# A change to a kernel

A Trainium2 kernel in raw Bass. Each change is traced through the code before it is run; then its result is given, and at the end why.

## The inputs

From the reference program:

~~~python
kernel_name = 'mk_flamingo_gated_d2_seqx_r4_2cb2d4'
~~~

The reference program's inputs, by name, type and shape:

~~~text
x: float32 [4, 512, 512]
ctx_512: float32 [4, 512, 128]
g_xattn: float32 [2]
g_ffn: float32 [2]
L0_xattn_W_k: float32 [128, 128]
L0_xattn_b_k: float32 [128]
L0_xattn_ln_gamma: float32 [512]
L0_xattn_ln_beta: float32 [512]
L0_ffn_w1: float32 [2048, 512]
L0_ffn_b1: float32 [2048]
L0_ffn_ln_g: float32 [2048]
L0_ffn_ln_b: float32 [2048]
L0_ffn_w2: float32 [512, 2048]
L0_ffn_b2: float32 [512]
L1_xattn_q_norm_w: float32 [512]
L1_xattn_k_norm_w: float32 [128]
L1_xattn_w_out: float32 [512, 512]
L1_ffn_gate_w: float32 [2816, 512]
L1_ffn_down_w: float32 [512, 1408]
L1_ffn_gate_norm_w: float32 [512]
L1_ffn_down_norm_w: float32 [1408]
~~~

## The kernel

This version passes the check below. Parts that the changes do not touch are left out, as marked.

~~~python
import concourse.bass as bass
from concourse import mybir
from contextlib import ExitStack
P = 128
W_CHUNKS = 8
LIFT = 256.0
BATCH, SEQ, DIM = 4, 512, 512
TILES = SEQ // P
CH = DIM // P
CTX = 128
INNER = 2048
IC = INNER // P
INTER = 1408
NC1 = INTER // P
HEADS, KV_HEADS = 16, 4
GROUP = HEADS // KV_HEADS
HD = DIM // HEADS
# ... lines 18 to 35 left out
        at = self.base + self.k
# ... lines 37 to 120 left out
        at = n % 4
# ... lines 122 to 141 left out
        at = 2 * p % 4
# ... lines 143 to 163 left out
class GateInputs:
# ... lines 165 to 185 left out
    def setup(self, pool):
# ... lines 187 to 227 left out
        at = self.xn[:, n % self.SLOTS, :]
        self.nc.scalar.activation(at, at, ACT.Copy, scale=self.qs[:, n:n + 1], bias=MAGIC + LIFT).then_inc(self.rounded, 1)
class Preparation:
    SPLITS = 3
    AUG = SPLITS * HD
    TURNED = 2
    EPS = 1e-5
    def __init__(self, nc, sb, sem, where, g):
# ... lines 236 to 248 left out
        width = TILES * HEADS * self.AUG
        self.qaug = parts[:, 0:width].rearrange("p (t h a) -> p t h a", t=TILES, h=HEADS)
        self.rest = parts[:, width + TILES * KV_HEADS * self.AUG:].bitcast(fp32)
        self.kaug = parts[:, width:width + TILES * KV_HEADS * self.AUG].rearrange("p (t h a) -> p t h a", t=TILES, h=KV_HEADS)
# ... lines 253 to 834 left out
def ffn0(nc, a, ph, sb, ps, sem, g):
# ... lines 836 to 844 left out
    END = TOTAL - 2
# ... lines 846 to 866 left out
    vec_loaded, setup, xqT_ready = s("vec_loaded"), s("setup"), s("xqT_ready")
# ... lines 868 to 877 left out
    with nc.Block() as block:
# ... lines 879 to 891 left out
        def _(dve):
# ... lines 893 to 926 left out
                dve.wait_ge(step, last)
                nc.vector.reciprocal(qs2[:, c], m2[:, c]).then_inc(qs2_ready, 1)
            def integers(n):
                if not valid(n):
                    return
                dve.wait_ge(qs2_ready, n + 1)
                nc.vector.tensor_scalar(h[:, n % HS, :], h2[:, n % H2S, :], qs2[:, n:n + 1], MAGIC + LIFT,
                                        ALU.mult, ALU.add).then_inc(rounded, 1)
            def second_half(n):
                if not valid(n):
                    return
                dve.wait_ge(q2t_done, 2 * n + 2)
                if n >= 2:
                    dve.wait_ge(y_done, n - 1)
                nc.vector.tensor_scalar(q2T[:, n % 2, IC // 2:, :].rearrange("p c n -> p (c n)"), t2_ps[1][:].bitcast(int16),
                                        -LIFT, None, ALU.add).then_inc(second_turned, 1)
            def residual(n):
                if not valid(n):
                    return
                x = xs[:, n, :]
                dve.wait_ge(dq2_ready, n + 1)
                dve.wait_ge(y_done, n + 1)
                nc.vector.scalar_tensor_tensor(out=x, in0=y_ps[:], scalar=dq2[:, n:n + 1], in1=x,
                                               op0=ALU.mult, op1=ALU.add).then_inc(y_read, 1)
            nc.vector.tensor_scalar(scale2[:], w0_scale[:, 1:2], gate4[:, 2:3], None, ALU.mult).then_inc(setup, 1)
            clip(4)
            store(4)
            for k in (6, 5, 7):
                clip(k)
                store(k)
            dve.wait_ge(g["vec0_loaded"], 16)
            nc.vector.tensor_scalar(b2g[:], b2g[:], gate4[:, 2:3], None, ALU.mult).then_inc(setup, 1)
            dve.wait_ge(vec_loaded, 32)
            for p in range(PAIRS - 1):
                n = 2 * p
                entry.centred(dve, p + 2)
                sloped(n)
                residual(n - 2)
                affine(n)
                largest(n)
                integers(n)
                entry.quantised(dve, p + 2)
                sloped(n + 1)
                second_half(n - 1)
                affine(n + 1)
                if 4 <= p < 7:
                    prep.weighted(dve, 0, p - 4)
                largest(n + 1)
                integers(n + 1)
                residual(n - 1)
                second_half(n)
                if p == 2:
                    dve.wait_ge(const_loaded, 112)
                    prep.keys_squared(dve, 0)
                if p == 3:
                    prep.keys_scaled(dve, 0)
                    dve.wait_ge(x_ready, TILES)
                    for i in range(TILES):
                        prep.statistics(dve, 0, i)
                    prep.statistics_end(dve, 0)
                if p == 6:
                    prep.weighted(dve, 0, 3)
            sloped(END)
            residual(END - 2)
# ... lines 991 to 998 stand in the diff
            largest(END + 1)
            integers(END + 1)
            residual(END)
            dve.wait_ge(up_done, 2 * TOTAL)
            prep.key_parts(dve, 0)
            second_half(END + 1)
            for i in range(TILES):
                prep.query_parts(dve, 0, i)
            residual(END + 1)
        @block.gpsimd
        def _(pool):
            small = entry.chain
            def scale(k):
                nc.gpsimd.tensor_scalar(h[:, 1 + k - CH, :], h[:, 1 + k - CH, :], winv[:, 1:2], MAGIC,
                                        ALU.mult, ALU.add).then_inc(chunk_stage[k], 1)
            def deviation(n):
                if not valid(n):
                    return
                c = slice(n, n + 1)
                pool.wait_ge(css_ready, n + 1)
                last = small.mark(nc.gpsimd.tensor_scalar(va[:, c], css[:, c], 1.0 / INNER, EPS, ALU.mult, ALU.add))
                pool.wait_ge(pstep, last)
                nc.gpsimd.tensor_tensor(rstd[:, c], va[:, c], minus_half[:, 0:1], ALU.pow).then_inc(rstd_ready, 1)
            def output_scale(n):
                if not valid(n):
                    return
                c = slice(n, n + 1)
                pool.wait_ge(ssq_ready, n + 1)
                last = small.mark(nc.gpsimd.tensor_scalar(ra[:, c], ssq[:, c], 1.0 / INNER, EPS, ALU.mult, ALU.add))
                pool.wait_ge(pstep, last)
                last = small.mark(nc.gpsimd.tensor_tensor(r2[:, c], ra[:, c], minus_half[:, 0:1], ALU.pow))
                pool.wait_ge(pstep, last)
                pool.wait_ge(qs2_ready, n + 1)
                nc.gpsimd.tensor_scalar(dq2[:, c], m2[:, c], r2[:, c], scale2[:], ALU.mult, ALU.mult).then_inc(dq2_ready, 1)
            def output_bias(n):
                if not valid(n):
                    return
                x = xs[:, n, :]
                pool.wait_ge(y_read, n + 1)
                nc.gpsimd.tensor_tensor(x, x, b2g[:], ALU.add).then_inc(x_ready, 1)
            scale(6)
            scale(7)
            pool.wait_ge(setup, 2)
            for p in range(PAIRS - 1):
                n = 2 * p
                deviation(n)
                entry.scale(pool, p + 2)
                output_scale(n - 1)
                output_bias(n - 2)
                if p == 3:
                    prep.keys_scale(pool, 0)
                deviation(n + 1)
                if p == 4:
                    for i in range(TILES):
                        prep.turn_keys(pool, 0, i)
                    prep.keys_turned(pool, 0)
                    prep.queries_scale(pool, 0)
                if 4 <= p < 7:
                    prep.turn_queries(pool, 0, p - 4)
                entry.terms(pool, p + 2)
                output_bias(n - 1)
                output_scale(n)
            deviation(END)
# ... lines 1062 to 1069 stand in the diff
            output_bias(END + 1)
            pool.wait_ge(x_ready, TOTAL)
        @block.scalar
        def _(act):
            def gather(n):
                if not valid(n):
                    return
                act.wait_ge(xqt_done, n + 1)
                if n >= 4:
                    act.wait_ge(up_done, 2 * (n - 3))
                nc.scalar.activation(xqT[:, n % 4, :, :].rearrange("p c n -> p (c n)"), t1_ps[:], ACT.Copy).then_inc(xqT_ready, 1)
            def silu(n, k):
                if not valid(n):
                    return
                if n >= HS and k == 0:
                    act.wait_ge(q2t_done, 2 * (n - HS + 1))
                if 1 <= n < HS and k == 0:
                    act.wait_ge(chunk_stage[CH + n - 1], 3)
                act.wait_ge(up_done, 2 * n + k + 1)
                nc.scalar.activation(h[:, n % HS, k * HALF:(k + 1) * HALF], up_ps[k][:], ACT.Silu,
                                     scale=dq1[:, n:n + 1]).then_inc(silu_done, 1)
            def gelu(n):
                if not valid(n):
                    return
                act.wait_ge(silu_done, 2 * n + 2)
                nc.scalar.activation(h[:, n % HS, :], h[:, n % HS, :], ACT.Gelu, accum_out=hsum[:, n:n + 1]).then_inc(gelu_done, 1)
                act.wait_ge(gelu_done, n + 1)
                nc.scalar.activation(nmu[:, n:n + 1], hsum[:, n:n + 1], ACT.Copy, scale=-1.0 / INNER).then_inc(nmu_ready, 1)
            def spread(n):
                if not valid(n):
                    return
                act.wait_ge(nmu_ready, n + 1)
                if n >= 1:
                    act.wait_ge(css_ready, n)
                nc.scalar.activation(junk1[:], h[:, n % HS, :], ACT.Square, bias=nmu[:, n:n + 1],
                                     accum_out=css[:, n:n + 1]).then_inc(css_ready, 1)
            def squares(n):
                if not valid(n):
                    return
                act.wait_ge(h2_ready, n + 1)
                if n >= 1:
                    act.wait_ge(ssq_ready, n)
                nc.scalar.activation(junk2[:], h2[:, n % H2S, :], ACT.Square, accum_out=ssq[:, n:n + 1]).then_inc(ssq_ready, 1)
            def first_half(n):
                if not valid(n):
                    return
                act.wait_ge(q2t_done, 2 * n + 1)
                if n >= 2:
                    act.wait_ge(y_done, n - 1)
                nc.scalar.activation(q2T[:, n % 2, 0:IC // 2, :].rearrange("p c n -> p (c n)"), t2_ps[0][:].bitcast(int16),
                                     ACT.Copy, bias=-LIFT).then_inc(first_turned, 1)
            def scale(k):
                nc.scalar.activation(h[:, 1 + k - CH, :], h[:, 1 + k - CH, :], ACT.Copy, scale=winv[:, 1:2],
                                     bias=MAGIC).then_inc(chunk_stage[k], 1)
            gather(0)
            gather(1)
            scale(5)
            for p in range(PAIRS - 1):
                n = 2 * p
                silu(n, 0)
                silu(n, 1)
                gelu(n)
                squares(n - 2)
                first_half(n - 2)
                spread(n)
                silu(n + 1, 0)
                squares(n - 1)
                gather(n + 2)
                silu(n + 1, 1)
                gelu(n + 1)
                spread(n + 1)
                first_half(n - 1)
                gather(n + 3)
            silu(END, 0)
            silu(END, 1)
            gelu(END)
            squares(END - 2)
            first_half(END - 2)
            spread(END)
            silu(END + 1, 0)
            squares(END - 1)
            silu(END + 1, 1)
            first_half(END - 1)
# ... lines 1153 to 1167 stand in the diff
                if not valid(n):
                    return
                pe.wait_ge(entry.terms_ready, n + 1)
                if n >= 1:
                    pe.wait_ge(xqT_ready, n)
                for c in range(CH + 1):
                    last = nc.tensor.transpose(t1_ps[:, c * P:(c + 1) * P], xq[:, n % 4, c * P:(c + 1) * P], ident_b[:])
                last.then_inc(xqt_done, 1)
            def up(n, k):
                if not valid(n):
                    return
                if k == 0:
                    pe.wait_ge(xqT_ready, n + 1)
                if n >= 1:
                    pe.wait_ge(silu_done, 2 * n + k - 1)
                for m in range(2):
                    at = k * HALF + m * DIM
                    for c in range(CH):
                        nc.tensor.matmul(up_ps[k][:, m * DIM:(m + 1) * DIM], xqT[:, n % 4, c, :],
                                         w1q[:, c, at:at + DIM], start=(c == 0), stop=False)
                    last = nc.tensor.matmul(up_ps[k][:, m * DIM:(m + 1) * DIM], xqT[:, n % 4, CH, :],
                                            b1x[:, at:at + DIM], start=False, stop=True)
                last.then_inc(up_done, 1)
            def turn_hidden(n, k):
                if not valid(n):
                    return
                if k == 0:
                    pe.wait_ge(rounded, n + 1)
                low = h[:, n % HS, :].bitcast(bf16).rearrange("p (n s) -> p n s", s=2)[:, :, 0]
                if n >= 1:
                    pe.wait_ge((first_turned, second_turned)[k], n)
                for c in range(IC // 2):
                    at = k * HALF + c * P
                    last = nc.tensor.transpose(t2_ps[k][:, c * P:(c + 1) * P], low[:, at:at + P], ident_b[:])
                last.then_inc(q2t_done, 1)
            def down(n, k):
                if not valid(n):
                    return
                if k == 0 and n >= 1:
                    pe.wait_ge(y_read, n)
                if n == 0:
                    for c in range(2 * k, 2 * k + 2):
                        pe.wait_ge(chunk_stage[CH + c], 3)
                pe.wait_ge((first_turned, second_turned)[k], n + 1)
                for c in range(k * IC // 2, (k + 1) * IC // 2):
                    last = nc.tensor.matmul(y_ps[:], q2T[:, n % 2, c, :], w2q[:, c, :], start=(c == 0), stop=(c == IC - 1))
                if k == 1:
                    last.then_inc(y_done, 1)
            pe.wait_ge(g["b1x_loaded"], 16 * 9)
            turn_inputs(0)
            turn_inputs(1)
            up(0, 0)
            up(0, 1)
            for p in range(PAIRS - 1):
                n = 2 * p
                up(n + 1, 0)
                turn_hidden(n - 2, 0)
                turn_hidden(n - 2, 1)
                up(n + 1, 1)
                down(n - 2, 0)
                turn_hidden(n - 1, 0)
                down(n - 2, 1)
                turn_inputs(n + 2)
                turn_inputs(n + 3)
# ... lines 1232 to 1254 left out
def xattn1(nc, a, ph, sb, ps, sem, g):
# ... lines 1256 to 1263 left out
    AUG, FULL = 3 * HD, 3 * HD + 2
    ONE_PAIR = (1.0 + 15.0 / 8192.0) / 128.0
# ... lines 1266 to 1290 left out
    kT = t("kT", [P, 2, KV_HEADS, SEQ], fp16)
# ... lines 1292 to 1297 left out
    stage = t("stage", [P, STAGES, ROOM])
    wabs, wtot, winv = t("wabs", [P, NP]), t("wtot", [P, 2]), t("winv", [P, 2])
    s_ps = [ps(f"c_s{k}", [P, SEQ], where=ph) for k in range(2)]
    e_ps = [ps(f"c_e{k}", [P, SEQ], where=ph) for k in range(3)]
    av_ps, y_ps = ps("c_av", [P, SEQ], where=ph), ps("c_y", [P, SEQ], where=ph)
    tr_ps = ps("c_tr", [P, 2 * SEQ], fp16, ph)
    row_ps = [bank[:].bitcast(fp16) for bank in e_ps]
    den_ps = tr_ps[:].bitcast(fp32)
    out_ps = [y_ps[:], den_ps, y_ps[:], den_ps]
    def turned_to(what, b):
        kind, at = what
        return kT[0:AUG, b % 2, 2 * at:2 * at + 2, :] if kind == "keys" else qaT[0:AUG, 2 * at:2 * at + 2, :]
    def heads_of(bank):
        return bank[0:AUG, :].rearrange("p (h n) -> p h n", h=2)
    wo_loaded, kctx_loaded, values_loaded = s("wo_loaded"), s("kctx_loaded"), s("values_loaded")
    setup, psetup, step = s("setup"), s("pool_setup"), s("dve_step")
    early_done, early_read = s("early_done"), s("early_read")
    tr_done, tr_read = s("tr_done"), s("tr_read")
    s_done, max_ready, nparts_ready = s("s_done"), s("max_ready"), s("nparts_ready")
    e_done, e_read, psum_ready = s("e_done"), s("e_read"), s("psum_ready")
    av_done, av_read, den_done, rden_ready, expanded, attn_ready = (
        s("av_done"), s("av_read"), s("den_done"), s("rden_ready"), s("expanded"), s("attn_ready"))
    y_done, y_read = s("y_done"), s("y_read")
    w_loaded = [s(f"w_loaded{k}") for k in range(STAGES)]
    wabs_ready, wtot_ready, wtot_done, w_scale_ready, winv_ready = (
        s("wabs_ready"), s("wtot_ready"), s("wtot_done"), s("w_scale_ready"), s("winv_ready"))
    scaled_ready, clipped, w_ready = s("w_scaled"), s("w_clipped"), s("w_ready")
    def region(slot, k):
        return probs[:, slot, START[k]:START[k] + GROUP * WIDTH[k]].rearrange("p (n q) -> p n q", n=GROUP)
    def group(u):
        return u // PER, u % PER
    def stage_of(m):
        return stage[:, m % STAGES, 0:PIECES[m % NP][3]]
    def target(k):
        kind, c, h, n = PIECES[k]
        if kind == "gate":
            return gateq[:, c, h * INTER:(h + 1) * INTER]
        return downq[:, c:h, :].rearrange("p c n -> p (c n)")
    KEYS_OUT, HEADS_OUT = (24, 26), (35, 38, 40, 45, 48, 51, 60, 63)
    SUM_END = 82
    FILLS = sorted([(SPAN * (b - 1) + at, b, ("keys", k)) for b in range(BATCH) for k, at in enumerate(KEYS_OUT)]
                   + [(SPAN * (b - 1) + at, b, ("heads", k)) for b in range(BATCH) for k, at in enumerate(HEADS_OUT)],
                   key=lambda f: f[0])
    TURN_AT = [f[0] for f in FILLS]
    TURNS = [f[1:] for f in FILLS]
    EARLY = sum(at < 0 for at in TURN_AT)
    END = UNITS + LAG + PER + 20
    INPUTS_AT = UNITS + LAG - 2
    EXP_FILL, ROWS_FILL = {}, {}
    for u in range(END):
        if 0 <= u - LAG < UNITS:
            EXP_FILL[u - LAG] = len(EXP_FILL) + len(ROWS_FILL)
        for k in range(2):
            if u >= ROWS_AT[k] and (u - ROWS_AT[k]) % PER == 0 and (u - ROWS_AT[k]) // PER < GROUPS:
                ROWS_FILL[(u - ROWS_AT[k]) // PER, k] = len(EXP_FILL) + len(ROWS_FILL)
    def exp_of(G, r):
        return EXP_FILL[G * PER + r] + 1
    def later(k):
        return k - EARLY + 1
    def TURNED_FOR(G):
        b, grp = G // KV_HEADS, G % KV_HEADS
        return later(max(k for k, f in enumerate(TURNS) if f[0] == b and f[1] in (("keys", grp // 2), ("heads", 2 * grp + 1))))
    def TURNS_BEFORE(b):
        return later(max(k for k, f in enumerate(TURNS) if f[0] == b - 1))
    def KEYS_BEFORE(b):
# ... lines 1363 to 1369 stand in the diff
        def _(sp):
            view = a["ctx"].rearrange("b (t p) d -> p b t d", p=P)
            gate = a["gateT"].rearrange("(c p) n -> p c n", p=P)
            down = a["downT"].rearrange("(c p) n -> p c n", p=P)
            def load_piece(m):
                kind, c, h, n = PIECES[m % NP]
                if STAGES <= m < NP + STAGES:
                    sp.wait_ge(wabs_ready, m - STAGES + 1)
                elif m >= NP + STAGES:
                    sp.wait_ge(w_ready, m - STAGES - NP + 1)
                if kind == "gate":
                    sp.dma_start(stage_of(m), gate[:, c, h * INTER:(h + 1) * INTER]).then_inc(w_loaded[m % STAGES], 16)
                else:
                    sp.dma_start(stage_of(m).rearrange("p (c n) -> p c n", n=DIM), down[:, c:h, :]).then_inc(w_loaded[m % STAGES], 16)
            def load_keys(b):
                sp.wait_ge(xk_ready, b)
                sp.dma_start(kctx[:], view[:, b]).then_inc(kctx_loaded, 16)
            def load_values(b):
                if b >= 2:
                    sp.wait_ge(av_done, (b - 1) * KV_HEADS)
                sp.dma_start(values[b % 2][:], view[:, b]).then_inc(values_loaded, 16)
            sp.dma_start(woT[:], a["w_outT"].rearrange("(c p) n -> p c n", p=P)).then_inc(wo_loaded, 16)
            load_values(1)
            load_keys(1)
            for m in range(4):
                load_piece(m)
            load_keys(2)
            for m in range(4, NP - 1):
                load_piece(m)
            load_keys(3)
            load_piece(NP - 1)
            load_piece(NP)
            load_values(2)
            for m in range(NP + 1, NP + 6):
                load_piece(m)
            load_values(3)
            for m in range(NP + 6, 2 * NP):
                load_piece(m)
            sp.dma_start(g["gw"][:], a["gate_w"].rearrange("(o n) -> o n", o=1).broadcast_to([P, DIM])).then_inc(g["vec1_loaded"], 16)
        KEYS, KEYS_SCALED, KEYS_TURNED, KEYS_SPLIT = 2, 5, 8, 18
        STATS = 9
        TURN, EACH, SPLIT = 16, 2, 4
        def at_batch(u, offset):
            b = (u - offset) // SPAN
            return b if (u - offset) % SPAN == 0 else None
        @block.gpsimd
        def _(pool):
            def summed(G):
                slot = G % 2
                pool.wait_ge(e_read, exp_of(G, 7))
                if G:
                    pool.wait_ge(den_done, G)
                nc.gpsimd.tensor_tensor(psum[:], region(slot, 0)[:, :, P:], region(slot, 1), ALU.add).then_inc(psum_ready, 1)
            def prepare(b, u):
                if u == KEYS:
                    prep.keys_scale(pool, b)
                if u == STATS:
                    prep.queries_scale(pool, b)
                if KEYS_TURNED <= u < KEYS_TURNED + TILES:
                    prep.turn_keys(pool, b, u - KEYS_TURNED)
                if u == KEYS_TURNED + TILES:
                    prep.keys_turned(pool, b)
# ... lines 1432 to 1439 stand in the diff
                b = u // SPAN + 1
                if b < BATCH:
                    prepare(b, u % SPAN)
                G, r = group(u - LAG - 7)
                if r == 0 and 0 <= G < GROUPS:
                    summed(G)
                if u == INPUTS_AT:
                    pool.wait_ge(w_scale_ready, 2)
                    inputs.setup(pool)
                if INPUTS_AT < u <= INPUTS_AT + 2:
                    inputs.scales(pool, u - INPUTS_AT - 1)
        @block.vector
        def _(dve):
            small = Tally(step)
            def prepare(b, u):
                if u == KEYS:
                    dve.wait_ge(kctx_loaded, 16 * b)
                    prep.keys_squared(dve, b)
                if u == KEYS_SCALED:
                    prep.keys_scaled(dve, b)
                if STATS - TILES <= u < STATS:
                    prep.statistics(dve, b, u - STATS + TILES)
                if u == STATS:
                    prep.statistics_end(dve, b)
                if u == KEYS_SPLIT:
                    dve.wait_ge(*KEYS_BEFORE(b))
                    prep.key_parts(dve, b)
                for i in range(TILES):
                    if u == TURN + EACH * i:
                        prep.weighted(dve, b, i)
                    if u == TURN + EACH * i + SPLIT:
                        prep.query_parts(dve, b, i)
            def early_out(k):
                b, what = TURNS[k]
                dve.wait_ge(early_done, k + 1)
                nc.vector.tensor_copy(turned_to(what, b), heads_of(early_ps[k])).then_inc(early_read, 1)
            def choices():
                for i in range(TILES):
                    nc.vector.tensor_copy(chosen[:, i, :].rearrange("p (n d) -> p n d", d=HD),
                                          ident[:].rearrange("p (n c) -> p n c", c=HD)[:, :, i:i + 1].broadcast_to([P, GROUP, HD])
                                          ).then_inc(setup, 1)
            def maximum(u):
                G, r = group(u)
                i, n, heads = QUERY_UNITS[r]
                dve.wait_ge(s_done, u + 1)
                nc.vector.tensor_reduce(nmax[:, G % 2, i, n:n + heads],
                                        s_ps[u % 2][:, 0:heads * (i + 1) * P].rearrange("p (n k) -> p n k", n=heads),
                                        axis=AX, op=ALU.max, negate=True).then_inc(max_ready, 1)
            def row_parts(G):
                dve.wait_ge(max_ready, (G + 1) * PER)
                if G >= 2:
                    dve.wait_ge(e_done, ROWS_FILL[G - 2, 1] + 1)
                last = small.mark(nc.vector.tensor_copy(nparts[:, G % 2, :, :, 0], nmax[:, G % 2, :, :]))
                dve.wait_ge(step, last)
                nc.vector.tensor_tensor(nparts[:, G % 2, :, :, 1], nmax[:, G % 2, :, :], nparts[:, G % 2, :, :, 0],
                                        ALU.subtract).then_inc(nparts_ready, 1)
            def inverse_sums(G):
                dve.wait_ge(den_done, G + 1)
                if G:
                    dve.wait_ge(expanded, G)
                nc.vector.reciprocal(rden[:], den_ps[:, 0:P]).then_inc(rden_ready, 1)
            def attended(G):
                dve.wait_ge(av_read, G + 1)
                dve.wait_ge(expanded, G + 1)
                out = attnT[:, G % KV_HEADS, :]
                nc.vector.tensor_tensor(out, out, y_ps[:], ALU.mult).then_inc(attn_ready, 1)
            def residual(b, i):
                n = b * TILES + i
                x = xs[:, n, :]
                dve.wait_ge(y_done, n + 1)
                nc.vector.scalar_tensor_tensor(out=x, in0=out_ps[i], scalar=gate4[:, 1:2], in1=x,
                                               op0=ALU.mult, op1=ALU.add).then_inc(y_read, 1)
            def clip(q):
                chunk = stage_of(NP + q)
                dve.wait_ge(scaled_ready, q + 1)
                nc.vector.tensor_scalar(chunk, chunk, MAGIC + 1.0, MAGIC - 1.0, ALU.min, ALU.max).then_inc(clipped, 1)
            def weight_scales():
                dve.wait_ge(wabs_ready, NP)
                nc.vector.tensor_reduce(wtot[:, 0:1], wabs[:, 0:GATES], axis=AX, op=ALU.add).then_inc(wtot_ready, 1)
                nc.vector.tensor_reduce(wtot[:, 1:2], wabs[:, GATES:], axis=AX, op=ALU.add).then_inc(wtot_ready, 1)
            def weight_inverses():
                dve.wait_ge(wtot_done, 1)
                nc.vector.tensor_scalar(w1_scale[:, 0:1], den_ps[:, 0:1], 1.0 / (2 * INTER * DIM), 1e-5,
                                        ALU.mult, ALU.max).then_inc(w_scale_ready, 1)
                nc.vector.tensor_scalar(w1_scale[:, 1:2], den_ps[:, 1:2], 1.0 / (INTER * DIM), 1e-5,
                                        ALU.mult, ALU.max).then_inc(w_scale_ready, 1)
# ... lines 1526 to 1536 stand in the diff
                if u % PER == PER - 1 and u < UNITS:
                    row_parts(u // PER)
                G, r = group(u - TOTALLED - 1)
                if r == 0 and 0 <= G < GROUPS:
                    inverse_sums(G)
                G, r = group(u - EXPANDED - 1)
                if r == 0 and 0 <= G < GROUPS:
                    attended(G)
                for i in range(TILES):
                    H, r = group(u - PROJECTED - i - 1)
                    if r == 0 and H % KV_HEADS == KV_HEADS - 1 and 0 <= H < GROUPS:
                        residual(H // KV_HEADS, i)
                b = u // SPAN + 1
                if b < BATCH:
                    prepare(b, u % SPAN)
                if u == SUM_END:
                    weight_scales()
                if u == SUM_END + 2:
                    weight_inverses()
                q, r = (u - QUANT_AT) // QUANT_EVERY, (u - QUANT_AT) % QUANT_EVERY
                if r == 1 and 0 <= q < NP:
                    clip(q)
                if u == INPUTS_AT:
                    dve.wait_ge(y_read, 2)
                    dve.wait_ge(g["vec1_loaded"], 16)
                if INPUTS_AT <= u < INPUTS_AT + 2:
                    inputs.weighted(dve, u - INPUTS_AT)
                    inputs.largest(dve, u - INPUTS_AT)
        @block.scalar
        def _(act):
            def early_out(k):
                b, what = TURNS[k]
                act.wait_ge(early_done, k + 1)
                nc.scalar.activation(turned_to(what, b), heads_of(early_ps[k]), ACT.Copy).then_inc(early_read, 1)
            def turned_out(k):
                b, what = TURNS[k]
                act.wait_ge(tr_done, later(k))
                nc.scalar.activation(turned_to(what, b), heads_of(tr_ps[:]), ACT.Copy).then_inc(tr_read, 1)
            def rows_out(G, k):
                fill = ROWS_FILL[G, k]
                act.wait_ge(e_done, fill + 1)
                h = G % KV_HEADS * GROUP + 2 * k
                nc.scalar.activation(qaT[AUG:FULL, h:h + 2, :], row_ps[fill % 3][AUG:FULL, :].rearrange("p (h n) -> p h n", h=2),
                                     ACT.Copy).then_inc(e_read, 1)
            def exponentials(u):
                G, r = group(u)
                k, n, heads = KEY_UNITS[r]
                if r == 0 and G >= 2:
                    act.wait_ge(av_done, G - 1)
                    act.wait_ge(den_done, G - 1)
                fill = EXP_FILL[u]
                act.wait_ge(e_done, fill + 1)
                width = heads * WIDTH[k]
                at = START[k] + n * WIDTH[k]
                nc.scalar.activation(probs[:, G % 2, at:at + width], e_ps[fill % 3][:, 0:width], ACT.Exp).then_inc(e_read, 1)
            def weighed_out(G):
                act.wait_ge(av_done, G + 1)
                if G >= KV_HEADS:
                    act.wait_ge(y_done, G // KV_HEADS * TILES)
                nc.scalar.activation(attnT[:, G % KV_HEADS, :], av_ps[:], ACT.Copy).then_inc(av_read, 1)
            def magnitudes(m):
                act.wait_ge(w_loaded[m % STAGES], 16 * (m // STAGES + 1))
                nc.scalar.activation(target(m), stage_of(m), ACT.Abs, accum_out=wabs[:, m:m + 1]).then_inc(wabs_ready, 1)
            def scale_piece(q):
# ... lines 1601 to 1608 left out
            for k in range(EARLY):
                if EARLY_BY[k] == "act":
# ... lines 1611 to 1644 left out
        def _(pe):
# ... lines 1646 to 1650 left out
            def turn(k):
# ... lines 1652 to 1664 left out
                for m, part in enumerate(blocks):
                    last = nc.tensor.transpose(bank[0:AUG, m * P:(m + 1) * P], part, ident_h[:])
                last.then_inc(done, 1)
            def scores(u):
# ... lines 1669 to 1676 left out
                for m in range(heads):
                    nc.tensor.matmul(s_ps[u % 2][:, m * width:(m + 1) * width],
                                     qaT[0:AUG, grp * GROUP + n + m, i * P:(i + 1) * P],
                                     kT[0:AUG, b % 2, grp, 0:width], start=True, stop=False)
# ... lines 1681 to 1683 left out
            def rows(G, k):
# ... lines 1685 to 1689 left out
                for m in range(2):
                    for i in range(TILES):
                        at = m * SEQ + i * P
                        last = nc.tensor.transpose(row_ps[fill % 3][AUG:FULL, at:at + P], nparts[:, G % 2, i, 2 * k + m, :], ident_h[:])
                last.then_inc(e_done, 1)
            def shifted(u):
                G, r = group(u)
                b, grp = G // KV_HEADS, G % KV_HEADS
                k, n, heads = KEY_UNITS[r]
                fill = EXP_FILL[u]
                if r == 0:
                    pe.wait_ge(e_read, ROWS_FILL[G, 1] + 1)
                if fill >= 3:
                    pe.wait_ge(e_read, fill - 2)
                width = WIDTH[k]
                h = grp * GROUP + n
                for m in range(heads):
                    nc.tensor.matmul(e_ps[fill % 3][:, m * width:(m + 1) * width], kT[0:FULL, b % 2, grp, k * P:(k + 1) * P],
                                     qaT[0:FULL, h + m, k * P:], start=True, stop=False)
                    last = nc.tensor.matmul(e_ps[fill % 3][:, m * width:m * width + P], mask[:], ident_b[:],
                                            start=False, stop=True)
                last.then_inc(e_done, 1)
            def weigh(G, k):
                b, grp = G // KV_HEADS, G % KV_HEADS
                if k == 0:
                    if G:
                        pe.wait_ge(av_read, G)
                    if b and grp == 0:
                        pe.wait_ge(values_loaded, 16 * b)
                pe.wait_ge(e_read, exp_of(G, (3, 7, 9, 10)[k]))
                for n in range(GROUP):
                    last = nc.tensor.matmul(av_ps[n * HD:(n + 1) * HD, k * P:], values[b % 2][:, k, grp * HD:(grp + 1) * HD],
                                            region(G % 2, k)[:, n, :], start=(k == 0), stop=(k == TILES - 1))
                if k == TILES - 1:
                    last.then_inc(av_done, 1)
            def total(G):
                take("tr", rden_ready, G + 1)
                pe.wait_ge(psum_ready, G + 1)
                pe.wait_ge(e_read, exp_of(G, PER - 1))
                parts = [region(G % 2, 0)[:, :, 0:P]] + [psum[:, :, i * P:(i + 1) * P] for i in range(TILES - 1)]
                parts = [(i, part) for i, part in enumerate(parts)] + [
                    (i, region(G % 2, k)[:, :, (i - k) * P:(i - k + 1) * P]) for k in (2, 3) for i in range(k, TILES)]
                for m, (i, part) in enumerate(parts):
                    for n in range(GROUP):
                        last = nc.tensor.matmul(den_ps[n * HD:(n + 1) * HD, 0:P], pattern[:, i, :], part[:, n, :],
                                                start=(m == 0), stop=(m == len(parts) - 1))
                last.then_inc(den_done, 1)
            def expand(G):
                take("y", attn_ready, G + 1)
                pe.wait_ge(rden_ready, G + 1)
                for i in range(TILES):
                    last = nc.tensor.matmul(y_ps[:, i * P:(i + 1) * P], chosen[:, i, :], rden[:], start=True, stop=True)
                last.then_inc(expanded, 1)
            def project(b, i):
                if i == 0:
                    pe.wait_ge(attn_ready, (b + 1) * KV_HEADS)
                take(("y", "tr")[i % 2], y_read, b * TILES + i + 1)
                for c in range(CH):
                    last = nc.tensor.matmul(out_ps[i], attnT[:, c, i * P:(i + 1) * P], woT[:, c, :],
                                            start=(c == 0), stop=(c == CH - 1))
                last.then_inc(y_done, 1)
            for k in range(EARLY):
                turn(k)
            pe.wait_ge(early_read, EARLY)
            pe.wait_ge(setup, 1)
            for u in range(END):
# ... lines 1756 to 1766 stand in the diff
                    shifted(u - LAG)
                for k in range(2):
                    G, r = group(u - ROWS_AT[k])
                    if r == 0 and 0 <= G < GROUPS:
                        rows(G, k)
                for k in range(EARLY, len(TURNS)):
                    if TURN_AT[k] == u:
                        turn(k)
                for k in range(TILES):
                    G, r = group(u - WEIGHED - k)
                    if r == 0 and 0 <= G < GROUPS:
                        weigh(G, k)
                G, r = group(u - TOTALLED)
                if r == 0 and 0 <= G < GROUPS:
                    total(G)
                G, r = group(u - EXPANDED)
                if r == 0 and 0 <= G < GROUPS:
                    expand(G)
                for i in range(TILES):
                    G, r = group(u - PROJECTED - i)
                    if r == 0 and G % KV_HEADS == KV_HEADS - 1 and 0 <= G < GROUPS:
                        project(G // KV_HEADS, i)
                if u == SUM_END + 1:
                    pe.wait_ge(wtot_ready, 2)
                    take("tr", w_scale_ready, 2)
                    nc.tensor.matmul(den_ps[:, 0:2], ones[:], wtot[:], start=True, stop=True).then_inc(wtot_done, 1)
def ffn1(nc, a, ph, sb, ps, sem, g):
    EPS = 1e-5
    xs, ident_b, gate4, minus_half, out_view = g["xs"], g["ident_b"], g["gate4"], g["minus_half"], g["out_view"]
    gateq, downq, w1_scale, inputs = g["gateq"], g["downq"], g["w1_scale"], g["inputs"]
    WIDTHS = (DIM, DIM, INTER - 2 * DIM)
    STARTS = (0, DIM, 2 * DIM)
    PARTS = len(WIDTHS)
    HALVES = ((0, 6), (6, NC1))
    TOTAL = BATCH * TILES
    def t(name, shape, dt=fp32):
        return sb("d_" + name, shape, dt, ph)
    def s(name):
        return sem("d_" + name, ph)
    dw = g["dw"]
    scale2 = t("scale2", [P, 1])
    xqT = t("xqT", [P, 2, CH, P], bf16)
    sg = t("sg", [P, 2, DIM])
    h, u = t("h", [P, 2, INTER]), t("u", [P, 3, INTER])
    junk = t("junk", [P, INTER], bf16)
    ssq, ra, r2 = t("ssq", [P, TOTAL]), t("ra", [P, TOTAL]), t("r2", [P, TOTAL])
    mx, e, inv, qs, dq = t("mx", [P, TOTAL]), t("e", [P, TOTAL]), t("inv", [P, TOTAL]), t("qs", [P, TOTAL]), t("dq", [P, TOTAL])
    q2T = t("q2T", [P, 2, NC1, P], bf16)
    gu_ps = [ps(f"d_gu{k}", [P, 2, DIM], where=ph) for k in range(2)]
    t1_ps = ps("d_t1", [P, DIM], bf16, ph)
    t2_ps = [ps(f"d_t2{k}", [P, 2 * DIM], bf16, ph) for k in range(2)]
    y_ps = ps("d_y", [P, DIM], where=ph)
    dw_loaded, pstep, scale_ready = s("dw_loaded"), s("pool_step"), s("scale_ready")
    xqT_ready, gu_done, sg_ready, h_ready = s("xqT_ready"), s("gu_done"), s("sg_ready"), s("h_ready")
    ssq_ready, u_ready, mx_ready, qs_ready, rounded = s("ssq_ready"), s("u_ready"), s("mx_ready"), s("qs_ready"), s("rounded")
    q2t_done, q2T_ready = s("q2t_done"), s("q2T_ready")
    y_done, x_ready, stored = s("y_done"), s("x_ready"), s("stored")
    def valid(n):
        return 0 <= n < TOTAL
    def low(rows):
        return rows.bitcast(bf16).rearrange("p (n s) -> p n s", s=2)[:, :, 0]
    with nc.Block() as block:
        @block.sync
        def _(sp):
# ... lines 1831 to 2051 left out
~~~

## The check

Each version is built for the chip and then run in the instruction-level simulator with its race detector on. The run must end, and the outputs must be finite and agree with the reference within bounds. A version can fail by a data race, a semaphore race, a deadlock, NaN or inf, wrong values, a read of memory that it has not written, or a refusal by the build. The simulator fills memory that was never written with NaN and refuses most reads of bytes that still belong to an earlier tile. The race detector takes semaphore waits and drains, with what follows from them, as order. Queue order serves between TensorE's matmuls and transposes, except in the row-tile case below; on another engine it does not order a compute instruction's write after an earlier compute instruction's read, whatever the distance. It also counts as data races, when nothing orders them, two engines on one PSUM bank and 32-partition quadrant, reads included; two matmuls from different row tiles of one tiling mode into one bank and quadrant; and two Pool instructions in which different Q7 cores both read or both write the same 16 partitions, the cores being counted from each operand's start partition. A wait on an engine's compute instruction covers its earlier compute instructions. Most reads of SBUF or PSUM bytes last written under another tensor's name are refused, padding included.

## Change 1, to the kernel above

~~~diff
--- before.py
+++ after.py
@@ -991,8 +991,8 @@
             affine(END)
             largest(END)
             integers(END)
+            second_half(END - 1)
             sloped(END + 1)
-            second_half(END - 1)
             affine(END + 1)
             residual(END - 1)
             second_half(END)
@@ -1062,8 +1062,8 @@
             output_scale(END - 1)
             output_bias(END - 2)
             deviation(END + 1)
+            output_scale(END)
             prep.turn_queries(pool, 0, TILES - 1)
-            output_scale(END)
             output_bias(END - 1)
             output_scale(END + 1)
             output_bias(END)
@@ -1153,15 +1153,15 @@
             gelu(END + 1)
             spread(END + 1)
             squares(END)
+            first_half(END)
             act.wait_ge(up_done, 2 * TOTAL)
             prep.keys_again(act, 0)
             prep.query_heads(act, 0, 0)
             prep.query_heads(act, 0, 1)
-            first_half(END)
             prep.query_heads(act, 0, 2)
             squares(END + 1)
+            first_half(END + 1)
             prep.query_heads(act, 0, 3)
-            first_half(END + 1)
         @block.tensor
         def _(pe):
             def turn_inputs(n):
@@ -1363,7 +1363,7 @@
         k = max(k for k, f in enumerate(TURNS) if f[0] == b - 1 and f[1][0] == "keys")
         return (early_done, k + 1) if k < EARLY else (tr_done, later(k))
     early_ps = [bank[:].bitcast(fp16) for bank in (e_ps[0], e_ps[1], e_ps[2], y_ps, av_ps)]
-    EARLY_BY = ("act", "dve", "act", "dve", "act")
+    EARLY_BY = ("dve", "act", "dve", "act", "dve")
     assert EARLY == len(EARLY_BY)
     with nc.Block() as block:
         @block.sync
@@ -1432,8 +1432,10 @@
                 for i in range(TILES):
                     if u == TURN + EACH * i:
                         prep.turn_queries(pool, b, i)
+            nc.gpsimd.memset(kT[AUG:FULL, :, :, :].bitcast(fp32), ONE_PAIR).then_inc(psetup, 1)
+            pool.wait_ge(psetup, 1)
             nc.gpsimd.memset(pattern[:], 0.0).then_inc(psetup, 1)
-            pool.wait_ge(psetup, 1)
+            pool.wait_ge(psetup, 2)
             for i in range(TILES):
                 nc.gpsimd.memset(pattern[:, i, :].rearrange("p (a c) -> p a c", c=TILES)[:, :, i], 1.0).then_inc(psetup, 1)
             for u in range(END):
@@ -1526,11 +1528,10 @@
                 dve.wait_ge(w_scale_ready, 2)
                 nc.vector.reciprocal(winv[:], w1_scale[:]).then_inc(winv_ready, 1)
             nc.vector.tensor_copy(mask[:], maskf[:]).then_inc(setup, 1)
-            nc.vector.memset(kT[AUG:FULL, :, :, :].bitcast(fp32), ONE_PAIR).then_inc(setup, 1)
-            choices()
             for k in range(EARLY):
                 if EARLY_BY[k] == "dve":
                     early_out(k)
+            choices()
             for u in range(END):
                 if u < UNITS:
                     maximum(u)
@@ -1756,11 +1757,11 @@
                 if u < UNITS:
                     scores(u)
                 if u == LAG:
-                    pe.wait_ge(setup, 2)
+                    pe.wait_ge(psetup, 1)
                 if u == TOTALLED:
-                    pe.wait_ge(psetup, 5)
+                    pe.wait_ge(psetup, 6)
                 if u == EXPANDED:
-                    pe.wait_ge(setup, 6)
+                    pe.wait_ge(setup, 5)
                 if u == PROJECTED:
                     pe.wait_ge(wo_loaded, 16)
                 if 0 <= u - LAG < UNITS:
~~~

### Trace

1. Hunks in order.
 - ffn0 Vector: `second_half(END - 1)` goes ahead of `sloped(END + 1)` (q2t_done, y_done, t2_ps[1], q2T, second_turned).
 - ffn0 Pool: `output_scale(END)` goes ahead of `turn_queries(pool, 0, TILES - 1)` (ssq_ready, qs2_ready, pstep, dq2).
 - ffn0 Scalar: `first_half(END)` goes ahead of the up_done wait; `first_half(END + 1)` goes ahead of `query_heads(act, 0, 3)`.
 - xattn1: EARLY_BY swaps engines for the five early banks.
 - Pool gains the memset of `kT[AUG:FULL]`; psetup counts shift.
 - Vector loses that memset; `choices()` follows the early copies.
 - PE waits become psetup 1, psetup 6, setup 5.

2. Vector move, with TOTAL = 16 and END = 14. `second_half(13)` waits q2t_done 28 and y_done 12. Could q2t_done 28 need `sloped(15)`? The 28th increment is `turn_hidden(13, 1)`, which needs rounded 14, already issued by `integers(13)` in trip p=6, and second_turned 13, from `second_half(12)` in that trip. Ahead of it on PE, `up(15, 1)` needs silu_done 30, from `silu(14, 1)`, and `down(12, ...)` needs y_read 12, from residuals 0 to 11. Scalar's `first_half(13)` follows `silu(15, 1)`, and neither waits for `sloped(15)`. The PE tail is left out, but none of these functions' waits leads back to the moved call. Its q2T slot 1 was last read by `down(11)`, closed by `dve.wait_ge(y_done, n - 1)`.

3. Pool move. `output_scale(14)` waits ssq_ready 15, from `squares(14)`, which Scalar issues before any of the moved prep calls and which waits only h2_ready 15 and ssq_ready 14. It also waits qs2_ready 15, from Vector's work for 14. Neither needs the last `turn_queries`. Each chained step inside is separated by `pool.wait_ge(pstep, last)`. The body of turn_queries is left out; no printed dependence is reversed.

4. Scalar moves. `first_half(14)` waits q2t_done 29 and y_done 13; `first_half(15)` waits q2t_done 31 and y_done 14. Could these wait for keys_again or query_heads through Vector? `turn_hidden(14, 0)` needs rounded 15; `turn_hidden(15, 0)` needs rounded 16, from `integers(END + 1)`, placed before `prep.key_parts(dve, 0)` and `query_parts`. first_turned 15 comes from `first_half(14)`, now earlier. y_done 14 is `down(13)`, fed by `second_half(13)` and `first_half(13)`. No edge returns. Overwriting q2T slots 0 and 1 is guarded by the y_done waits inside the function, so it does not lean on the up_done wait that it passed.

5. EARLY_BY. Offsets 24, 26, 35, 38, 40 give five fills, with `assert EARLY == len(EARLY_BY)` still five. Vector now copies banks e0, e2, av; Scalar copies e1, y. Each fill has its own bank, so two engines do not share one while copying. Does PE or a later writer race a Vector copy? PE holds at `pe.wait_ge(early_read, EARLY)`, the full 5 whichever engines supply them. Scalar's later `turned_out` into the same kT or qaT rows waits tr_done, whose PE instruction follows that wait. PSUM fp16 reads into SBUF are legal for both engines, as the Trainium skill's PSUM page allows any read dtype.

6. The new Pool memset: `kT[96:98]` as fp32, [2, 2, 4, 256], SBUF, so Pool may write it. ONE_PAIR is 2^-7 times (1 + 15/8192): bits 0x3C003C00, two fp16 ones. Which cores? Counted from start partition 96, core 0 serves 96–97, while the pattern memset, starting at 0, has core 6 there. The Trainium skill's GPSIMD page says consecutive Pool instructions do not order cores. The line `pool.wait_ge(psetup, 1)` stands between the two, so they are ordered. On the earlier side, ffn0's Pool ends with `pool.wait_ge(x_ready, TOTAL)`, covering its instructions.

7. Counts. psetup: kT 1, pattern zero 2, four strided ones 6. Pool waits 1 then 2, so neither can be met by another increment. PE waits 1 at LAG, directly before the first `shifted`, the first reader of rows 96–97; `scores` stops at AUG. PE waits 6 at TOTALLED for the whole pattern. setup: mask 1, choices 2 to 5. Mask is read in `shifted`; was its wait lost with `setup, 2`? No: `pe.wait_ge(setup, 1)` precedes the loop, and the mask copy is Vector's first increment. `chosen` is read in `expand` after setup 5.

8. `choices()` after the copies: Vector waits early_done 1, 3, 5. PE issues all early turns before any setup wait shown; the start of `turn` is left out. No cycle appears, since choices is needed only at EXPANDED.

9. Nothing found. The riskiest access is the Pool memset at partition 96 with its shifted cores, closed by `pool.wait_ge(psetup, 1)` towards the pattern and by PE's psetup 1 towards `shifted`. Residual doubt lies in left-out waits of prep and the PE tail. The forecast is a pass.

Verdict before the run: it passes the check (chance of passing: 86 in 100).

### Result

The version passed the check. It also gave the right result on a Trainium2 chip.

## Why change 1 passed

A near version failed with a data race:

~~~text
RaceCondition: Serialization hazard (Pool instruction with Q7 core 0 writing SBUF partitions 96-111 then Pool instruction with Q7 core 6 writing SBUF partitions 96-111): the earlier instruction is Pool instruction #214 and engine Pool is only synchronized with Pool instructions through #213 when the current instruction issues; two Q7 cores both reading, or both writing, the same 16 SBUF partitions at the same time can corrupt data and hang the Pool engine (seen on trn2 hardware). Make the Pool engine wait for the earlier instruction's completion before it issues the current one.
Earlier instruction:
[cut]
~~~

From that version to this one:

~~~diff
--- before.py
+++ after.py
@@ -1434,4 +1434,5 @@
                         prep.turn_queries(pool, b, i)
             nc.gpsimd.memset(kT[AUG:FULL, :, :, :].bitcast(fp32), ONE_PAIR).then_inc(psetup, 1)
+            pool.wait_ge(psetup, 1)
             nc.gpsimd.memset(pattern[:], 0.0).then_inc(psetup, 1)
             pool.wait_ge(psetup, 2)
~~~

The riskiest point is the kT memset, which moves from Vector to Pool. Only a wait now stands between it and `nc.gpsimd.memset(pattern[:], 0.0)`.

`kT[AUG:FULL]` starts at partition 96, and the Q7 cores are counted from the operand's start, so core 0 writes there. In the pattern memset the message shows core 6 writing partitions 96-111. Different bytes do not help, because the check counts two cores writing the same 16 partitions at once as a race. The Trainium skill's GPSIMD page says that consecutive Pool instructions are not a barrier between cores.

The line that keeps it right is `pool.wait_ge(psetup, 1)` between the two memsets. Only the kT memset can have made that count 1 by then, so the wait means that the memset has completed.

The near version differs by that line alone. Its message names core 0 then core 6 on 96-111, with Pool synchronized only through #213 when #214 is the earlier instruction. Its remaining `pool.wait_ge(psetup, 2)` follows the pattern memset, too late for this pair. In the kernel before the change, Vector wrote these kT rows, so Pool had no such pair.

The deciding rule is the check's, spelled out in the message. This version also gave the right result on a chip.

The trace in hindsight. The forecast was right. Step 6 decided it: it placed core 0 on partitions 96-97 and core 6 there in the pattern memset, and closed the pair with `pool.wait_ge(psetup, 1)`. The near version's message confirms both cores.

The recount agrees: psetup 1, 2 and 6, setup 5, q2t_done 28, 29 and 31, early_done 1, 3 and 5.

Step 3 leaned on the left-out body of turn_queries, step 2 on the left-out PE tail, and step 8 on the left-out start of `turn`. The passing run settles those doubts for this version in the simulator, and the chip run gave the right result.

To carry over. When a memset moves to Pool with an operand starting at a partition other than 0, count the Q7 cores from each operand's start and look for a completion wait between it and every Pool neighbour in which a different core writes the same 16 partitions. A wait placed after the second instruction does not order that pair.
